# Finer-grained hand-offs between ScalarE and TensorE in the MLP tail: the `z` copy, layer 1 and layer 2

A Trainium2 kernel in raw Bass, reviewed for correctness before it was run.

## The reference

~~~python
import numpy as np
import jax
import jax.numpy as jnp
def _softmax(x, axis=-1):
    return jax.nn.softmax(x, axis=axis)
def _gelu(x):
    return jax.nn.gelu(x, approximate=True)
def _silu(x):
    return jax.nn.silu(x)
def _sigmoid(x):
    return jax.nn.sigmoid(x)
def _layernorm(x, axis=-1, eps=1e-05):
    m = jnp.mean(x, axis=axis, keepdims=True)
    v = jnp.var(x, axis=axis, keepdims=True)
    return (x - m) / jnp.sqrt(v + eps)
def _scatter_add(tgt, idx, src, axis=0):
    return tgt.at[idx].add(src)
def _segment_sum(src, seg, n):
    return jax.ops.segment_sum(src, seg, n)
kernel_name = 'mk_dlrm_tower_d1_rec_r8_0c36bf'
def setup_inputs(seed: int=0):
    np.random.seed(seed)
    _w = jnp.asarray
    def _rec_inputs():
        import jax
        import jax.numpy as jnp
        _tk = jax.random.key(seed)
        dense_ctx = jax.random.normal(jax.random.fold_in(_tk, 190), (2048, 16), jnp.float32)
        ids = jnp.stack([jax.random.randint(jax.random.fold_in(_tk, 200 + f), (2048,), 0, v, jnp.int32) for f, v in enumerate([12500, 1250, 1000, 1250, 12500, 125000, 125000, 125000, 1250, 1000, 12500, 1000, 1250, 12500, 1250, 1250])], axis=1)
        tbl_0 = 0.05 * jax.random.normal(jax.random.fold_in(_tk, 500 + 0), (12500, 16), jnp.float32)
        tbl_1 = 0.05 * jax.random.normal(jax.random.fold_in(_tk, 500 + 1), (1250, 16), jnp.float32)
        tbl_2 = 0.05 * jax.random.normal(jax.random.fold_in(_tk, 500 + 2), (1000, 16), jnp.float32)
        tbl_3 = 0.05 * jax.random.normal(jax.random.fold_in(_tk, 500 + 3), (1250, 16), jnp.float32)
        tbl_4 = 0.05 * jax.random.normal(jax.random.fold_in(_tk, 500 + 4), (12500, 16), jnp.float32)
        tbl_5 = 0.05 * jax.random.normal(jax.random.fold_in(_tk, 500 + 5), (125000, 16), jnp.float32)
        tbl_6 = 0.05 * jax.random.normal(jax.random.fold_in(_tk, 500 + 6), (125000, 16), jnp.float32)
        tbl_7 = 0.05 * jax.random.normal(jax.random.fold_in(_tk, 500 + 7), (125000, 16), jnp.float32)
        tbl_8 = 0.05 * jax.random.normal(jax.random.fold_in(_tk, 500 + 8), (1250, 16), jnp.float32)
        tbl_9 = 0.05 * jax.random.normal(jax.random.fold_in(_tk, 500 + 9), (1000, 16), jnp.float32)
        tbl_10 = 0.05 * jax.random.normal(jax.random.fold_in(_tk, 500 + 10), (12500, 16), jnp.float32)
        tbl_11 = 0.05 * jax.random.normal(jax.random.fold_in(_tk, 500 + 11), (1000, 16), jnp.float32)
        tbl_12 = 0.05 * jax.random.normal(jax.random.fold_in(_tk, 500 + 12), (1250, 16), jnp.float32)
        tbl_13 = 0.05 * jax.random.normal(jax.random.fold_in(_tk, 500 + 13), (12500, 16), jnp.float32)
        tbl_14 = 0.05 * jax.random.normal(jax.random.fold_in(_tk, 500 + 14), (1250, 16), jnp.float32)
        tbl_15 = 0.05 * jax.random.normal(jax.random.fold_in(_tk, 500 + 15), (1250, 16), jnp.float32)
        _rk = jax.random.fold_in(_tk, 7)
        r_x0 = -0.000233584 + 0.999828 * jax.random.normal(jax.random.fold_in(_rk, 101), (2048, 39, 16), jnp.float32)
        W_top1 = 0.0606339 * jax.random.normal(jax.random.fold_in(_tk, 801), (272, 512), jnp.float32)
        W_top2 = 0.0441942 * jax.random.normal(jax.random.fold_in(_tk, 802), (512, 256), jnp.float32)
        W_top3 = 0.0625 * jax.random.normal(jax.random.fold_in(_tk, 803), (256, 1), jnp.float32)
        b_top1 = jnp.zeros((512,), jnp.float32)
        b_top2 = jnp.zeros((256,), jnp.float32)
        return (dense_ctx, ids, tbl_0, tbl_1, tbl_2, tbl_3, tbl_4, tbl_5, tbl_6, tbl_7, tbl_8, tbl_9, tbl_10, tbl_11, tbl_12, tbl_13, tbl_14, tbl_15, r_x0, W_top1, b_top1, W_top2, b_top2, W_top3)
    dense_ctx, ids, tbl_0, tbl_1, tbl_2, tbl_3, tbl_4, tbl_5, tbl_6, tbl_7, tbl_8, tbl_9, tbl_10, tbl_11, tbl_12, tbl_13, tbl_14, tbl_15, r_x0, W_top1, b_top1, W_top2, b_top2, W_top3 = _rec_inputs()
    def _L0_rec_setup():
        import jax, jax.numpy as jnp
        import numpy as np
        B, S, F, D, K = (1024, 16, 39, 16, 16)
        key = jax.random.key(seed)
        k1, k2, k3, k4, k5 = jax.random.split(key, 5)
        xl = jax.random.normal(k1, (B, S, D), dtype=jnp.float32)
        x0 = jax.random.normal(k2, (B, F, D), dtype=jnp.float32)
        w = jnp.broadcast_to(jnp.eye(D, dtype=jnp.float32), (K, D, D)) + 0.02 * jax.random.normal(k3, (K, D, D), dtype=jnp.float32)
        alpha = jnp.ones((S * F, K), dtype=jnp.float32) + 0.02 * jax.random.normal(k4, (S * F, K), dtype=jnp.float32)
        hv = jnp.ones((K, D, 1), dtype=jnp.float32) + 0.02 * jax.random.normal(k5, (K, D, 1), dtype=jnp.float32)
        return {'xl': xl, 'x0': x0, 'w': w, 'alpha': alpha, 'hv': hv}
    _L0_rec_all = _L0_rec_setup()
    _L0_rec_in = {k: v for k, v in _L0_rec_all.items() if k in ('w', 'alpha', 'hv')}
    del _L0_rec_all
    return {'dense_ctx': dense_ctx, 'ids': ids, 'tbl_0': tbl_0, 'tbl_1': tbl_1, 'tbl_2': tbl_2, 'tbl_3': tbl_3, 'tbl_4': tbl_4, 'tbl_5': tbl_5, 'tbl_6': tbl_6, 'tbl_7': tbl_7, 'tbl_8': tbl_8, 'tbl_9': tbl_9, 'tbl_10': tbl_10, 'tbl_11': tbl_11, 'tbl_12': tbl_12, 'tbl_13': tbl_13, 'tbl_14': tbl_14, 'tbl_15': tbl_15, 'r_x0': r_x0, 'W_top1': W_top1, 'b_top1': b_top1, 'W_top2': W_top2, 'b_top2': b_top2, 'W_top3': W_top3, 'L0_rec_w': _L0_rec_in['w'], 'L0_rec_alpha': _L0_rec_in['alpha'], 'L0_rec_hv': _L0_rec_in['hv']}
def reference(dense_ctx, ids, tbl_0, tbl_1, tbl_2, tbl_3, tbl_4, tbl_5, tbl_6, tbl_7, tbl_8, tbl_9, tbl_10, tbl_11, tbl_12, tbl_13, tbl_14, tbl_15, r_x0, W_top1, b_top1, W_top2, b_top2, W_top3, L0_rec_w, L0_rec_alpha, L0_rec_hv):
    import jax
    import jax.numpy as jnp
    def _L0_rec_ref(xl, x0, w, alpha, hv):
        import jax, jax.numpy as jnp
        import numpy as np
        B, S, F, D, K = (1024, 16, 39, 16, 16)
        b, s, d = xl.shape
        f = x0.shape[1]
        A = jnp.repeat(x0, s, axis=1)
        Bm = jnp.repeat(xl, f, axis=2).reshape(b, s * f, d)
        out = jnp.einsum('bnh,bnd,nk,khd,kd->bkh', A, Bm, alpha, w, hv[..., 0])
        return out
    e = jnp.stack([tbl_0[ids[:, 0]], tbl_1[ids[:, 1]], tbl_2[ids[:, 2]], tbl_3[ids[:, 3]], tbl_4[ids[:, 4]], tbl_5[ids[:, 5]], tbl_6[ids[:, 6]], tbl_7[ids[:, 7]], tbl_8[ids[:, 8]], tbl_9[ids[:, 9]], tbl_10[ids[:, 10]], tbl_11[ids[:, 11]], tbl_12[ids[:, 12]], tbl_13[ids[:, 13]], tbl_14[ids[:, 14]], tbl_15[ids[:, 15]]], axis=1)
    z = _L0_rec_ref(e, r_x0, L0_rec_w, L0_rec_alpha, L0_rec_hv)
    z = z.reshape(z.shape[0], -1)
    h = jnp.concatenate([z, dense_ctx], axis=1)
    h = jnp.maximum(h @ W_top1 + b_top1, 0.0)
    h = jnp.maximum(h @ W_top2 + b_top2, 0.0)
    y = h @ W_top3
    return y
_drawn_inputs = setup_inputs
def setup_inputs(seed=0):
    import zlib
    import numpy as np
    out = dict(_drawn_inputs(seed))
    spreads = {'b_top1': (0.0, 0.1), 'b_top2': (0.0, 0.1)}
    factors = {}
    for name, (base, spread) in spreads.items():
        noise = np.random.default_rng([zlib.crc32(name.encode()), seed]).standard_normal(out[name].shape)
        drawn = base * np.exp(spread * noise) if base else spread * noise
        out[name] = jnp.asarray(drawn.astype(out[name].dtype))
    for name, factor in factors.items():
        out[name] = (out[name] * factor).astype(out[name].dtype)
    return out
~~~

## The kernel before

This version passed the check below.

~~~python
from contextlib import ExitStack
import numpy as np
import concourse.bass as bass
from concourse import mybir
F32 = mybir.dt.float32
F32R = mybir.dt.float32r
F16 = mybir.dt.float16
BF16 = mybir.dt.bfloat16
I32 = mybir.dt.int32
ALU = mybir.AluOpType
ACT = mybir.ActivationFunctionType
AX_X = mybir.AxisListType.X
P = 128
VOCAB = [12500, 1250, 1000, 1250, 12500, 125000, 125000, 125000, 1250, 1000, 12500, 1000, 1250, 12500, 1250, 1250]
B, F, H, D, K = 2048, 39, 16, 16, 16
S = len(VOCAB)
E = S * D
REP = F
BLOCK = S * D
J = 8
ONE_HOT = [2, 9, 11, 1, 3, 8, 12, 14, 15]
GATHERED = [s for s in range(S) if s not in ONE_HOT]
RC = 125
ROWS = 2 * RC
DIGITS = [VOCAB[s] // ROWS for s in ONE_HOT]
DMAX = max(DIGITS)
NSMALL = len(ONE_HOT)
COLS = [2 * q * D for q in DIGITS]
COL0 = [sum(COLS[:n]) for n in range(NSMALL)]
W = sum(COLS)
PARTS = 3
TILES = B // P
HALF, QUARTER = B // 2, B // 4
GB = 256
TPG = GB // P
GROUPS = B // GB
QT = TILES // 4
HP = H // 2
F8 = -(-F // 8)
FM = 32
MC = J // 2
NC = MC + 1
EXW = MC * P + P
XLP = (NC + 1) // 2
N1, N2 = 512, 256
DC = 16
def first_value(f):
    return BLOCK * f // REP
def spread_runs():
    runs = []
    for lo, hi in ((0, FM), (FM, F)):
        for odd in (0, 1):
            fs = list(range(lo + odd, hi, 2))
            while fs:
                n = 1
                while n < len(fs) and first_value(fs[n]) == first_value(fs[0]) + 13 * n:
                    n += 1
                n -= n > 1 and first_value(fs[n - 1]) + J > E
                width = min(J, E - first_value(fs[0]))
                runs.append((fs[0], n, first_value(fs[0]), width))
                fs = fs[n:]
    return runs
RUNS = spread_runs()
FIRST_COLS = COL0[3]
LAST_COEF_AT = (2, 4, 6, 8)
PREFETCH = 3
UNITS_AT = (0, 2, 1, 2, 1, 2, 1)
LAYER1_AT, LAYER2_AT = (0, 1), 2
def units_at(step):
    first, at = NSMALL * (step // (2 * NC) + 1), step % (2 * NC)
    if first >= 4 * NSMALL or at >= len(UNITS_AT):
        return range(0)
    return range(first + sum(UNITS_AT[:at]), first + sum(UNITS_AT[:at + 1]))
def gathered_by(g):
    return 16 * TPG * len(GATHERED) * (g // 2 + 1)
def shape_constants():
    e = np.arange(F * BLOCK).reshape(F, D, D)
    first = np.array([first_value(f) for f in range(F)])[:, None, None, None]
    slot = (e[:, :, None, :] // REP) == first + np.arange(J)[None, None, :, None]
    slot_mask = np.zeros((F8 * 8, D, P), np.float32)
    slot_mask[0:F] = slot.reshape(F, D, P)
    slot_mask = slot_mask.reshape(F8, P, P).transpose(1, 0, 2).reshape(P, F8 * P)
    slot_block = (np.arange(P)[:, None] // D == np.arange(J)[None]).astype(np.float32)
    rows = np.arange(P)
    half = np.stack([rows // FM % 2 == 0, rows // FM % 2 == 1, rows // 64 == 0, rows // 64 == 1], 1)
    low_digit = np.arange(P)[:, None] + RC * np.arange(2)
    high_digit = np.broadcast_to(np.arange(DMAX), (P, DMAX))
    return slot_mask, np.concatenate([slot_block, half, low_digit, high_digit], 1).astype(np.float32)
def dlrm_tower(nc, ids, ids_d, small_tables, tables, x0_m, x0_l, dense_t, alpha, w_hv, w1z, w1d, w2, b2, w3,
               slot_mask, masks, y):
    with ExitStack() as ctx:
        def sb(name, shape, dt=F32):
            return ctx.enter_context(nc.sbuf_tensor(name, shape, dt))
        def sem(name):
            return ctx.enter_context(nc.semaphore(name))
        ident = sb("ident", [P, P])
        warm = sb("warm", [P, 2])
        ids_sb = sb("ids_sb", [P, TILES, S], I32)
        e_all = sb("e_all", [P, TILES * E])
        spread = sb("spread", [P, 2, TPG, EXW])
        x0_main = sb("x0_main", [P, 2, HP, GB])
        x0_last = sb("x0_last", [P, 2, HP, GB])
        prod = sb("prod", [P, NC, HP, GB])
        coef = sb("coef", [P, NC, HP, 2 * K])
        z_sb = sb("z_sb", [P, 2, 2, GB])
        h1_sb = sb("h1_sb", [P, N1 // P, GB])
        h2_sb = sb("h2_sb", [P, N2 // P, GB])
        y_sb = sb("y_sb", [P, GROUPS, GB // 4])
        dense_sb = sb("dense_sb", [P, B], F32R)
        w1z_sb = sb("w1z_sb", [P, 2, N1])
        w1d_sb = sb("w1d_sb", [P, N1], F32R)
        w2_sb = sb("w2_sb", [P, N1 // P, N2])
        b2_sb = sb("b2_sb", [P, N2 // P])
        w3_sb = sb("w3_sb", [P, N2 // P])
        masks_sb = sb("masks_sb", [P, J + 6 + DMAX])
        block_sb, half_sb = masks_sb[:, 0:J], masks_sb[:, J:J + 4]
        low_sb, high_sb = masks_sb[0:RC, J + 4:J + 6], masks_sb[:, J + 6:J + 6 + DMAX]
        parts = sb("parts", [RC, PARTS, W], BF16)
        onehot = sb("onehot", [RC, NSMALL, 2, QUARTER], BF16)
        low16 = sb("low16", [P, NSMALL * TILES], F16)
        low_h = sb("low_h", [P, 2, NSMALL, QUARTER], F16)
        pick = sb("pick", [P, NSMALL * TILES, DMAX])
        picked = sb("picked", [P, 2, QT * DMAX * D])
        low_dram = nc.dram_tensor("low_dram", [4, NSMALL, QUARTER], F16, kind="Internal").ap()
        alpha_sb = sb("alpha_sb", [P, F8, K])
        w_hv_sb = sb("w_hv_sb", [P, K * H + K])
        wh_sb = sb("wh_sb", [P, K, H])
        bsum_sb = sb("bsum_sb", [P, F + 1, K])
        arena = prod[:, :, :, :].rearrange("p c h b -> p (c h b)")
        at = [0]
        def early(n):
            at[0] += n
            assert at[0] <= 3 * HP * GB
            return arena[:, at[0] - n:at[0]]
        wblock = prod[:, 3, :, :].rearrange("p h (j b) -> p (h j) b", b=H)
        wblock = wblock.rearrange("p (k j) h -> p k j h", k=K)
        blast = prod[:, 4, :, :].rearrange("p h (f j) -> p (h f) j", j=J)
        blast = blast.rearrange("p (k h f) j -> p k h f j", k=K, h=2)
        mask_sb = early(F8 * P)
        alpha_block = early(F8 * 8 * K).rearrange("p (c f k) -> p c f k", c=F8, f=8)
        table_sb = early(W)
        rest_sb = early(W)[0:RC, :]
        ids_i = early(2 * NSMALL * TILES).bitcast(I32).rearrange("p (a c) -> p a c", a=2)
        ids_f = early(2 * NSMALL * TILES).rearrange("p (a c) -> p a c", a=2)
        high = early(4 * NSMALL * TILES).rearrange("p (i a c) -> p i a c", i=2, a=2)
        dense_stage = x0_last[:, 1, :, :].rearrange("p h b -> p (h b)")
        dense_f = [dense_stage[:, a * HALF:(a + 1) * HALF] for a in range(2)]
        w1d_f = z_sb[:, 0, :, :].rearrange("p a b -> p (a b)")
        bank = [ctx.enter_context(nc.psum_tensor(f"bank{i}", [P, 512], F32)) for i in range(8)]
        z_ps = bank[0:2]
        t_ps = bank[2:4]
        h1_ps = bank[4:6]
        look_ps = bank[6:8]
        def value_bank(g, i):
            return t_ps[(XLP * g + i) % 2]
        h2_ps, y_ps = h1_ps[1], h1_ps[0]
        b_ps, c_ps, c4_ps = bank[0:2], bank[4], bank[5]
        prep_in = sem("prep_in")
        masks_in = sem("masks_in")
        coef_in = sem("coef_in")
        table_in = sem("table_in")
        mlp_in = sem("mlp_in")
        pads_done = sem("pads_done")
        dense_in = sem("dense_in")
        dense_high = sem("dense_high")
        dense_low = sem("dense_low")
        warm_ready = sem("warm_ready")
        ident_done = sem("ident_done")
        ids_in = sem("ids_in")
        digits_in = sem("digits_in")
        digit_step = sem("digit_step")
        low_ready = sem("low_ready")
        low_stored = sem("low_stored")
        low_in = [[sem(f"low_in{u}_{i}") for i in range(NSMALL // 3)] for u in range(2)]
        pick_ready = sem("pick_ready")
        wh_done = sem("wh_done")
        alpha_spread = sem("alpha_spread")
        bsum_done = sem("bsum_done")
        bsum_copied = sem("bsum_copied")
        wblock_done = sem("wblock_done")
        blast_done = sem("blast_done")
        c_done = sem("c_done")
        coef_done = sem("coef_done")
        split_step = sem("split_step")
        onehot_ready = sem("onehot_ready")
        onehot_used = sem("onehot_used")
        picked_out = sem("picked_out")
        looked_up = sem("looked_up")
        gathered = [sem(f"gathered{i}") for i in range(2)]
        main_in = [sem(f"main_in{i}") for i in range(2)]
        last_in = [sem(f"last_in{i}") for i in range(2)]
        spread_ready = sem("spread_ready")
        transposed = sem("transposed")
        product_ready = sem("product_ready")
        contracted = sem("contracted")
        z_ready = sem("z_ready")
        h1_summed = sem("h1_summed")
        h1_ready = sem("h1_ready")
        h2_summed = sem("h2_summed")
        h2_ready = sem("h2_ready")
        y_summed = sem("y_summed")
        y_ready = sem("y_ready")
        stored = sem("stored")
        PREP_LOADS, MLP_LOADS, DENSE_LOADS = 2, 4, 2
        block = ctx.enter_context(nc.Block())
        @block.sync
        def _(sp):
            sp.dma_start(ids_i, ids_d).then_inc(digits_in, 16)
            sp.dma_start(masks_sb[:, :], masks).then_inc(masks_in, 16)
            sp.dma_start(w_hv_sb[:, :], w_hv.unsqueeze(0).broadcast_to([J, D, K * H + K])).then_inc(coef_in, 16)
            sp.dma_start(alpha_sb[:, :, :], alpha.rearrange("(c p) k -> p c k", p=P)).then_inc(prep_in, 16)
            sp.dma_start(mask_sb, slot_mask).then_inc(prep_in, 16)
            sp.dma_start(table_sb, small_tables).then_inc(table_in, 16)
            def load_low(u):
                if u >= 2:
                    sp.wait_ge(onehot_ready, 2 * NSMALL * (u - 1))
                for n in range(0, NSMALL, 3):
                    sp.dma_start(low_h[:, u % 2, n:n + 3, :].rearrange("p n b -> p (n b)"),
                                 low_dram[u, n:n + 3, :].rearrange("n b -> (n b)").unsqueeze(0).broadcast_to(
                                     [P, 3 * QUARTER])).then_inc(low_in[u % 2][n // 3], 16)
            sp.wait_ge(low_stored, 16)
            load_low(0)
            def load_main(g, p):
                for j in range(2):
                    sp.dma_start(x0_main[64 * j:64 * j + 2 * FM, p, :, :], x0_m[g]).then_inc(main_in[p], 16)
            def load_last(g, p):
                sp.dma_start(x0_last[:, p, :, :], x0_l[g].unsqueeze(1).broadcast_to(
                    [2 * 8, J, HP * GB])).then_inc(last_in[p], 16)
            sp.dma_start(dense_stage, dense_t).then_inc(dense_in, 16)
            sp.dma_start(w1d_f, w1d).then_inc(dense_in, 16)
            load_main(0, 0)
            load_low(1)
            load_last(0, 0)
            load_main(1, 1)
            sp.dma_start(w1z_sb[:, :, :], w1z.rearrange("(a p) n -> p a n", p=P)).then_inc(mlp_in, 16)
            sp.dma_start(w2_sb[:, :, :], w2.rearrange("(a p) n -> p a n", p=P)).then_inc(mlp_in, 16)
            sp.dma_start(w3_sb[:, :], w3).then_inc(mlp_in, 16)
            sp.wait_ge(dense_low, 4)
            load_last(1, 1)
            for g in range(2, GROUPS):
                sp.wait_ge(product_ready, NC * (g - 2) + MC)
                if g % 2 == 0 and g // 2 + 1 < 4:
                    load_low(g // 2 + 1)
                load_main(g, g % 2)
                sp.wait_ge(product_ready, NC * (g - 1))
                load_last(g, g % 2)
            sp.wait_ge(y_ready, GROUPS)
            sp.dma_start(y.rearrange("(g q b) a -> q g (b a)", g=GROUPS, q=4), y_sb[0:97:32, :, :]).then_inc(stored, 16)
            sp.wait_ge(stored, 16)
        @block.gpsimd
        def _(pool):
            pool.dma_start(ids_sb[:, :, :], ids).then_inc(ids_in, 16)
            pool.memset(ident[:, :], 0.0).then_inc(ident_done, 1)
            pool.wait_ge(ident_done, 1)
            pool.affine_select(out=ident[:, :], in_=ident[:, :], compare_op=ALU.not_equal, fill=1.0, base=0,
                               pattern=[[-1, P]], channel_multiplier=1).then_inc(ident_done, 1)
            pool.wait_ge(ids_in, 16)
            for g in range(GROUPS):
                if g >= 2:
                    pool.wait_ge(gathered[g % 2], gathered_by(g - 2))
                for t in range(g * TPG, (g + 1) * TPG):
                    for s in GATHERED:
                        pool.indirect_dma_start(
                            out=e_all[:, t * E + s * D:t * E + (s + 1) * D], out_offset=None,
                            in_=tables[s], in_offset=bass.IndirectOffsetOnAxis(ap=ids_sb[:, t, s:s + 1], axis=0),
                        ).then_inc(gathered[g % 2], 16)
        @block.scalar
        def _(act):
            act.wait_ge(warm_ready, 1)
            act.activation(warm[:, 1:2], warm[:, 0:1], ACT.Copy)
            act.dma_start(b2_sb[:, :], b2).then_inc(mlp_in, 16)
            def spread_weights():
                act.wait_ge(wh_done, 1)
                act.wait_ge(masks_in, 16)
                for j in range(J):
                    last = act.activation(wblock[:, :, j, :], wh_sb[:, :, :], ACT.Copy, scale=block_sb[:, j:j + 1])
                last.then_inc(wblock_done, 1)
            def spread_sums():
                act.wait_ge(bsum_done, 1)
                act.activation(bsum_sb[:, FM:FM + 8, :], b_ps[1][:, 0:8 * K].rearrange("p (f k) -> p f k", k=K),
                               ACT.Copy).then_inc(bsum_copied, 1)
                act.activation(bsum_sb[:, 0:FM, :], b_ps[0][:, :].rearrange("p (f k) -> p f k", k=K),
                               ACT.Copy).then_inc(bsum_copied, 1)
                act.wait_ge(bsum_copied, 1)
                for j in range(J):
                    last = act.activation(
                        blast[:, :, :, :, j],
                        bsum_sb[:, FM:FM + 8, :].rearrange("p f k -> p k f").unsqueeze(2).broadcast_to([P, K, 2, 8]),
                        ACT.Copy, scale=block_sb[:, j:j + 1])
                last.then_inc(blast_done, 1)
            def copy_coef():
                act.wait_ge(c_done, 2)
                for h in range(2):
                    act.activation(coef[:, 0:MC, :, h * K:(h + 1) * K].rearrange("p c a k -> p (c a) k"),
                                   c_ps[:, :].rearrange("p (k c) -> p c k", k=K), ACT.Copy, scale=half_sb[:, h:h + 1])
                    last = act.activation(coef[:, MC, :, h * K:(h + 1) * K],
                                          c4_ps[:, 0:K * H].rearrange("p (k a h) -> p h a k", k=K, h=2)[:, h],
                                          ACT.Copy, scale=half_sb[:, 2 + h:3 + h])
                last.then_inc(coef_done, 1)
            act.wait_ge(low_ready, 1)
            act.dma_start(low_dram.rearrange("u n b -> (u n b)").rearrange("(p c) -> p c", p=P), low16[:, :]).then_inc(low_stored, 16)
            spread_weights()
            spread_sums()
            def round_dense():
                act.wait_ge(dense_in, 16 * DENSE_LOADS)
                for a in range(2):
                    act.activation(dense_sb[:, a * HALF:(a + 1) * HALF], dense_f[a], ACT.Copy).then_inc(dense_high, 1)
                act.activation(w1d_sb[:, :], w1d_f, ACT.Copy).then_inc(dense_high, 1)
            def spread_group(g, p):
                act.wait_ge(gathered[p], gathered_by(g))
                act.wait_ge(looked_up, NSMALL * (g // 2 + 1))
                last = None
                for f0, count, i0, width in RUNS:
                    for odd in range(2):
                        src = window(g, i0, count, width)
                        if f0 < FM:
                            dst = spread[:, p, :, 0:MC * P].rearrange("p t (j h f) -> p t j h f", j=J, h=2)[
                                :, :, 0:width, odd, f0:f0 + 2 * count - 1:2]
                        else:
                            dst = spread[:, p, :, MC * P:EXW].rearrange("p t (h f j) -> p t h f j", h=2, f=8)[
                                :, :, odd, f0 - FM:f0 - FM + 2 * count - 1:2, 0:width].rearrange("p t f j -> p t j f")
                        last = act.activation(dst, src, ACT.Copy)
                last.then_inc(spread_ready, 1)
            def window(g, i0, count, width):
                first = e_all[:, g * TPG * E + i0:g * TPG * E + i0 + 1]
                return bass.AP(first.tensor, first.offset, [list(first.ap[0]), [E, TPG], [1, width], [13, count]])
            def relu1(m, i):
                act.wait_ge(h1_summed, 2 * m + (i + 1))
                act.activation(h1_sb[:, 2 * i:2 * i + 2, :],
                               h1_ps[i][:, :].rearrange("p (a b) -> p a b", a=2), ACT.Relu).then_inc(h1_ready, 1)
            def relu2(m):
                act.wait_ge(h2_summed, m + 1)
                if m == 0:
                    act.wait_ge(mlp_in, 16 * MLP_LOADS)
                for a in range(2):
                    act.activation(h2_sb[:, a, :], h2_ps[:, a * GB:(a + 1) * GB], ACT.Relu,
                                   bias=b2_sb[:, a:a + 1]).then_inc(h2_ready, 1)
            def copy_y(m):
                act.wait_ge(y_summed, m + 1)
                act.activation(y_sb[:, m, :], y_ps[:, 0:GB // 4], ACT.Copy).then_inc(y_ready, 1)
            def copy_z(g, p):
                act.wait_ge(contracted, NC * (g + 1))
                if g == 0:
                    act.wait_ge(dense_low, 4)
                act.activation(z_sb[:, p, :, :], z_ps[p][:, :].rearrange("p (a b) -> p a b", a=2),
                               ACT.Copy).then_inc(z_ready, 1)
            round_dense()
            act.wait_ge(pads_done, 1)
            spread_group(0, 0)
            copy_coef()
            for g in range(GROUPS):
                p = g % 2
                for c in range(NC):
                    for i in range(2):
                        if g > 0 and c == LAYER1_AT[i]:
                            relu1(g - 1, i)
                if g < GROUPS - 1:
                    spread_group(g + 1, 1 - p)
                if g > 0:
                    relu2(g - 1)
                    copy_y(g - 1)
                copy_z(g, p)
            for i in range(2):
                relu1(GROUPS - 1, i)
            relu2(GROUPS - 1)
            copy_y(GROUPS - 1)
        @block.vector
        def _(dve):
            dve.memset(warm[:, 0:1], 0.0).then_inc(warm_ready, 1)
            def split_dense():
                dve.wait_ge(dense_high, 3)
                for a in range(2):
                    cols = slice(a * HALF, (a + 1) * HALF)
                    dve.tensor_tensor(dense_sb[64:P, cols], dense_f[a][64:P, :], dense_sb[64:P, cols],
                                      ALU.subtract).then_inc(dense_low, 1)
                for q in (32, 96):
                    dve.tensor_tensor(w1d_sb[q:q + 32, :], w1d_f[q:q + 32, :], w1d_sb[q:q + 32, :],
                                      ALU.subtract).then_inc(dense_low, 1)
            def find_digits():
                dve.wait_ge(digits_in, 16)
                dve.tensor_copy(ids_f, ids_i).then_inc(digit_step, 1)
                dve.wait_ge(digit_step, 1)
                dve.tensor_scalar(high[:, 1, :, :], ids_f, float(ROWS), None, ALU.is_ge).then_inc(digit_step, 1)
                for q in range(2, DMAX):
                    dve.wait_ge(digit_step, q)
                    dve.scalar_tensor_tensor(high[:, q % 2, :, :], ids_f, float(ROWS * q), high[:, 1 - q % 2, :, :],
                                             ALU.is_ge, ALU.add).then_inc(digit_step, 1)
                dve.wait_ge(digit_step, DMAX)
                dve.scalar_tensor_tensor(low16[:, :], high[:, 1 - DMAX % 2, 0, :], float(-ROWS), ids_f[:, 0, :], ALU.mult,
                                         ALU.add).then_inc(low_ready, 1)
            def make_pick():
                dve.wait_ge(masks_in, 16)
                dve.tensor_tensor(pick[:, :, :], high[:, 1 - DMAX % 2, 1, :].unsqueeze(2).broadcast_to([P, NSMALL * TILES, DMAX]),
                                  high_sb.unsqueeze(1).broadcast_to([P, NSMALL * TILES, DMAX]),
                                  ALU.is_equal).then_inc(pick_ready, 1)
            def split_tables(part, cols):
                rows, rest = table_sb[0:RC, cols], rest_sb[:, cols]
                dve.tensor_copy(parts[:, 0, cols], rows).then_inc(split_step, 1)
                dve.wait_ge(split_step, 4 * part + 1)
                dve.tensor_tensor(rest, rows, parts[:, 0, cols], ALU.subtract).then_inc(split_step, 1)
                dve.wait_ge(split_step, 4 * part + 2)
                dve.tensor_copy(parts[:, 1, cols], rest).then_inc(split_step, 1)
                dve.wait_ge(split_step, 4 * part + 3)
                dve.tensor_tensor(parts[:, 2, cols], rest, parts[:, 1, cols], ALU.subtract).then_inc(split_step, 1)
            def spread_alpha():
                dve.wait_ge(prep_in, 16 * PREP_LOADS)
                dve.tensor_tensor(alpha_block, alpha_sb[:, :, :].unsqueeze(2).broadcast_to([P, F8, 8, K]),
                                  block_sb.unsqueeze(1).unsqueeze(3).broadcast_to([P, F8, 8, K]),
                                  ALU.mult).then_inc(alpha_spread, 1)
            def multiply_weights():
                dve.wait_ge(coef_in, 16)
                dve.tensor_tensor(wh_sb[:, :, :], w_hv_sb[:, 0:K * H].rearrange("p (k h) -> p k h", k=K),
                                  w_hv_sb[:, K * H:].unsqueeze(2).broadcast_to([P, K, H]), ALU.mult).then_inc(wh_done, 1)
            def make_onehot(i):
                n, u = i % NSMALL, i // NSMALL
                dve.wait_ge(low_in[u % 2][n // 3], 16 * (u // 2 + 1))
                if u > 0:
                    dve.wait_ge(onehot_used, i - NSMALL + 1)
                for c in range(2):
                    dve.tensor_scalar(onehot[:, n, c, :], low_h[0:RC, u % 2, n, :], low_sb[:, c:c + 1], None,
                                      ALU.is_equal).then_inc(onehot_ready, 1)
            def pick_rows(i):
                n, u = i % NSMALL, i // NSMALL
                q, s = DIGITS[n], ONE_HOT[n]
                dve.wait_ge(onehot_used, i + 1)
                if i >= 2:
                    dve.wait_ge(looked_up, i - 1)
                found = picked[:, i % 2, 0:QT * q * D].rearrange("p (t d q) -> p t d q", t=QT, q=q)
                at = n * TILES + u * QT
                dve.tensor_tensor(found, look_ps[i % 2][:, 0:QT * q * D].rearrange("p (t d q) -> p t d q", t=QT, q=q),
                                  pick[:, at:at + QT, 0:q].unsqueeze(2).broadcast_to([P, QT, D, q]),
                                  ALU.mult).then_inc(picked_out, 1)
                dve.wait_ge(picked_out, i + 1)
                dve.tensor_reduce(
                    e_all[:, :].rearrange("p (t i) -> p t i", i=E)[:, u * QT:(u + 1) * QT, s * D:(s + 1) * D],
                    found, AX_X, ALU.add).then_inc(looked_up, 1)
            find_digits()
            pads = spread[:, :, :, MC * P:EXW].rearrange("p a t (h c) -> p (a t) h c", h=2)
            dve.memset(pads[:, :, :, (F - FM) * J - 1:64], 0.0).then_inc(pads_done, 1)
            multiply_weights()
            spread_alpha()
            make_pick()
            dve.wait_ge(table_in, 16)
            split_tables(0, slice(0, FIRST_COLS))
            dve.wait_ge(split_step, 4)
            for n in range(PREFETCH):
                make_onehot(n)
            split_tables(1, slice(FIRST_COLS, W))
            dve.wait_ge(pick_ready, 1)
            dve.wait_ge(low_ready, 1)
            for n in range(NSMALL):
                pick_rows(n)
                if n + PREFETCH < NSMALL:
                    make_onehot(n + PREFETCH)
            split_dense()
            for i in units_at(0):
                make_onehot(i)
            dve.wait_ge(bsum_done, 1)
            for g in range(GROUPS):
                p = g % 2
                dve.wait_ge(main_in[p], 32 * (g // 2 + 1))
                for c in range(NC):
                    if c == MC:
                        dve.wait_ge(last_in[p], 16 * (g // 2 + 1))
                    dve.wait_ge(transposed, XLP * g + (c // 2 + 1))
                    if g > 0:
                        dve.wait_ge(contracted, NC * (g - 1) + (c + 1))
                    if g == 0 and c == 3:
                        dve.wait_ge(c_done, 2)
                    x0 = x0_main if c < MC else x0_last
                    dve.tensor_tensor(prod[:, c, :, :], x0[:, p, :, :],
                                      value_bank(g, c // 2)[:, c % 2 * GB:(c % 2 + 1) * GB].unsqueeze(1).broadcast_to(
                                          [P, HP, GB]), ALU.mult).then_inc(product_ready, 1)
                    for i in units_at(NC * g + c):
                        pick_rows(i)
                    for i in units_at(NC * g + c + 1):
                        make_onehot(i)
        @block.tensor
        def _(pe):
            def sum_alpha():
                pe.wait_ge(prep_in, 16 * PREP_LOADS)
                pe.wait_ge(alpha_spread, 1)
                for c in range(F8):
                    last = pe.matmul(b_ps[c // 4][:, c % 4 * P:(c % 4 + 1) * P], mask_sb[:, c * P:(c + 1) * P],
                                     alpha_block[:, c, :, :].rearrange("p f k -> p (f k)"), start=True, stop=True)
                last.then_inc(bsum_done, 1)
            def main_coef(k):
                for j in range(2):
                    for odd in range(2):
                        row = 64 * j + 32 * odd
                        last = pe.matmul(c_ps[row:row + FM, k * MC * HP:(k + 1) * MC * HP], bsum_sb[:, 0:FM, k],
                                         wblock[:, k, j::2, odd::2], start=True, stop=True)
                if k == K - 1:
                    last.then_inc(c_done, 1)
            def last_coef(k):
                last = pe.matmul(c4_ps[:, k * H:(k + 1) * H], blast[:, k, :, :, :].rearrange("p h f j -> p (h f j)"),
                                 wh_sb[:, k, :], start=True, stop=True)
                if k == K - 1:
                    last.then_inc(c_done, 1)
            def look_up(i):
                n, u = i % NSMALL, i // NSMALL
                w = DIGITS[n] * D
                if i >= 2:
                    pe.wait_ge(picked_out, i - 1)
                pe.wait_ge(onehot_ready, 2 * (i + 1))
                for t in range(QT):
                    at = t * P
                    for c in range(2):
                        for part in range(PARTS):
                            col = COL0[n] + c * w
                            last = pe.matmul(look_ps[i % 2][:, t * w:(t + 1) * w], onehot[:, n, c, at:at + P],
                                             parts[:, part, col:col + w], start=(t == 0 and c == 0 and part == 0),
                                             stop=(c == 1 and part == PARTS - 1), skip_group_check=True)
                last.then_inc(onehot_used, 1)
            sum_alpha()
            pe.wait_ge(bsum_copied, 2)
            pe.wait_ge(wblock_done, 1)
            for k in range(K):
                main_coef(k)
            pe.wait_ge(split_step, 4)
            made = 0
            for n in range(NSMALL):
                if n == 3:
                    pe.wait_ge(split_step, 8)
                look_up(n)
                if n in LAST_COEF_AT:
                    pe.wait_ge(blast_done, 1)
                    for k in range(made, made + K // len(LAST_COEF_AT)):
                        last_coef(k)
                    made += K // len(LAST_COEF_AT)
            def transpose_values(g, i):
                p = g % 2
                if i == 0:
                    pe.wait_ge(spread_ready, g + 1)
                if i == 2:
                    pe.wait_ge(product_ready, NC * g + 2)
                elif g > 0:
                    pe.wait_ge(product_ready, NC * (g - 1) + (MC, NC)[i])
                for c in range(2 * i, min(2 * i + 2, NC)):
                    for t in range(TPG):
                        col = c % 2 * GB + t * P
                        last = pe.transpose(value_bank(g, i)[:, col:col + P],
                                            spread[:, p, t, c * P:(c + 1) * P], ident[:, :])
                last.then_inc(transposed, 1)
            def contract(g, p, c):
                pe.wait_ge(product_ready, NC * g + (c + 1))
                for a in range(2):
                    for q in range(4):
                        last = pe.matmul(z_ps[p][32 * q:32 * q + 32, a * GB:(a + 1) * GB], coef[:, c, 4 * a + q, :],
                                         prod[:, c, 4 * a + q, :], start=(c == 0 and a == 0), stop=(c == NC - 1),
                                         skip_group_check=True)
                last.then_inc(contracted, 1)
            def layer1(m, p, i):
                if m > 0 and i == 0:
                    pe.wait_ge(y_ready, m)
                out = [h1_ps[i][:, a * GB:(a + 1) * GB] for a in range(2)]
                cols = [slice((2 * i + a) * P, (2 * i + a + 1) * P) for a in range(2)]
                if m == 0 and i == 0:
                    pe.wait_ge(dense_low, 4)
                    pe.wait_ge(mlp_in, 16 * MLP_LOADS)
                for a in range(2):
                    pe.matmul(out[a], w1d_sb[:, cols[a]], dense_sb[:, m * GB:(m + 1) * GB], start=(a == 0), stop=False,
                              skip_group_check=True)
                if i == 0:
                    pe.wait_ge(z_ready, m + 1)
                for a in range(2):
                    for k in range(2):
                        last = pe.matmul(out[a], w1z_sb[:, k, cols[a]], z_sb[:, p, k, :], start=False, stop=(k == 1),
                                         skip_group_check=True)
                last.then_inc(h1_summed, 1)
            def layer2(m):
                out = [h2_ps[:, a * GB:(a + 1) * GB] for a in range(2)]
                cols = [slice(a * P, (a + 1) * P) for a in range(2)]
                pe.wait_ge(h1_ready, 2 * m + 2)
                for a in range(2):
                    for c in range(N1 // P):
                        last = pe.matmul(out[a], w2_sb[:, c, cols[a]], h1_sb[:, c, :], start=(c == 0),
                                         stop=(c == N1 // P - 1))
                last.then_inc(h2_summed, 1)
            def layer3(m):
                pe.wait_ge(h2_ready, 2 * m + 2)
                for a in range(2):
                    for q in range(4):
                        last = pe.matmul(y_ps[32 * q:32 * q + 1, 0:GB // 4], w3_sb[:, a:a + 1],
                                         h2_sb[:, a, q * (GB // 4):(q + 1) * (GB // 4)], start=(a == 0), stop=(a == 1))
                last.then_inc(y_summed, 1)
            pe.wait_ge(ident_done, 2)
            transpose_values(0, 0)
            transpose_values(0, 1)
            pe.wait_ge(coef_done, 1)
            for g in range(GROUPS):
                p = g % 2
                for c in range(NC):
                    for i in units_at(NC * g + c):
                        look_up(i)
                    contract(g, p, c)
                    if c == 1:
                        transpose_values(g, 2)
                    for i in range(2):
                        if g > 0 and c == LAYER1_AT[i]:
                            layer1(g - 1, 1 - p, i)
                    if g > 0 and c == LAYER2_AT:
                        layer2(g - 1)
                    if g < GROUPS - 1 and c >= MC - 1:
                        transpose_values(g + 1, c - (MC - 1))
                if g > 0:
                    layer3(g - 1)
            m, p = GROUPS - 1, (GROUPS - 1) % 2
            layer1(m, p, 0)
            layer1(m, p, 1)
            layer2(m)
            layer3(m)
def kernel(dense_ctx, ids, r_x0, W_top1, b_top1, W_top2, b_top2, W_top3, L0_rec_w, L0_rec_alpha, L0_rec_hv, **tables):
    import numpy as _np
    import concourse.bacc as _bacc
    from concourse import mybir as _mybir
    from concourse.bass_utils import run_bass_kernel_spmd as _run
    flat = lambda a: _np.ascontiguousarray(_np.asarray(a))
    ids, w1, hv = flat(ids), flat(W_top1), flat(L0_rec_hv)
    slot_mask, masks = shape_constants()
    x0 = _np.zeros((B, FM + 8, H), _np.float32)
    x0[:, 0:F] = flat(r_x0)
    x0 = x0.reshape(GROUPS, GB, FM + 8, HP, 2).transpose(0, 4, 2, 3, 1)
    small = _np.concatenate([flat(tables[f"tbl_{s}"]).reshape(q, 2, RC, D).transpose(2, 1, 3, 0).reshape(RC, -1)
                             for s, q in zip(ONE_HOT, DIGITS)], 1)
    hot = ids[:, ONE_HOT]
    rows_to = lambda a, n: _np.concatenate([a, _np.zeros((n - a.shape[0],) + a.shape[1:], a.dtype)], 0)
    arrays = {
        "ids": flat(ids.reshape(TILES, P, S).transpose(1, 0, 2)),
        "ids_d": flat(_np.stack([hot.T.reshape(NSMALL, 4, QUARTER).transpose(1, 0, 2).reshape(P, NSMALL * TILES),
                                 hot.reshape(TILES, P, NSMALL).transpose(1, 2, 0).reshape(P, NSMALL * TILES)], 1)),
        **{f"tbl_{s}": flat(tables[f"tbl_{s}"]) for s in GATHERED},
        "x0_m": flat(x0[:, :, 0:FM]).reshape(GROUPS, 2 * FM, HP * GB),
        "x0_l": flat(x0[:, :, FM:FM + 8]).reshape(GROUPS, 2 * 8, HP * GB),
        "small_tables": rows_to(small, P),
        "dense_t": _np.tile(rows_to(_np.concatenate([flat(dense_ctx).T, _np.ones((1, B), _np.float32)], 0), 32), (4, 1)),
        "alpha": _np.concatenate([flat(L0_rec_alpha), _np.zeros(((8 * F8 - F) * S, K), _np.float32)], 0),
        "w_hv": _np.concatenate([flat(L0_rec_w).transpose(2, 0, 1).reshape(D, K * H), hv[:, :, 0].T], 1),
        "w1z": flat(w1[:K * H].reshape(K, H, N1).transpose(1, 0, 2).reshape(K * H, N1)),
        "w1d": _np.tile(rows_to(_np.concatenate([w1[K * H:], flat(b_top1)[None]], 0), 32), (4, 1)),
        "w2": flat(W_top2),
        "b2": flat(flat(b_top2).reshape(2, P).T),
        "w3": flat(flat(W_top3).reshape(2, P).T),
        "slot_mask": slot_mask,
        "masks": masks,
    }
    nc = _bacc.Bacc("TRN2", target_bir_lowering=False, num_devices=1)
    aps = {n: nc.dram_tensor(n, a.shape, _mybir.dt.from_np(a.dtype), kind="ExternalInput").ap() for n, a in arrays.items()}
    table_aps = {s: aps.pop(f"tbl_{s}") for s in GATHERED}
    y = nc.dram_tensor("y", (B, 1), _mybir.dt.float32, kind="ExternalOutput").ap()
    dlrm_tower(nc, tables=table_aps, y=y, **aps)
    return _run(nc, [arrays], core_ids=[0]).results[0]["y"]
~~~

## The change

The change lets TensorE begin layer 2, and the `z` part of layer 1, as soon as the first half of its input is in SBUF. `copy_z` becomes two activations that each bump `z_ready`, and layer 1 runs with the contraction half `k` outermost, waiting for each half separately. Layer 2 runs with the contraction chunk `c` outermost, so chunks 0 and 1 need only the first `relu1`. The two output halves share one PSUM bank, so only the first matmul there carries `start`.

~~~diff
--- before.py
+++ after.py
@@ -341,10 +341,10 @@
             def copy_z(g, p):
                 act.wait_ge(contracted, NC * (g + 1))
                 if g == 0:
                     act.wait_ge(dense_low, 4)
-                act.activation(z_sb[:, p, :, :], z_ps[p][:, :].rearrange("p (a b) -> p a b", a=2),
-                               ACT.Copy).then_inc(z_ready, 1)
+                for a in range(2):
+                    act.activation(z_sb[:, p, a, :], z_ps[p][:, a * GB:(a + 1) * GB], ACT.Copy).then_inc(z_ready, 1)
             round_dense()
             act.wait_ge(pads_done, 1)
             spread_group(0, 0)
             copy_coef()
@@ -560,23 +560,24 @@
                     pe.wait_ge(mlp_in, 16 * MLP_LOADS)
                 for a in range(2):
                     pe.matmul(out[a], w1d_sb[:, cols[a]], dense_sb[:, m * GB:(m + 1) * GB], start=(a == 0), stop=False,
                               skip_group_check=True)
-                if i == 0:
-                    pe.wait_ge(z_ready, m + 1)
-                for a in range(2):
-                    for k in range(2):
+                for k in range(2):
+                    if i == 0:
+                        pe.wait_ge(z_ready, 2 * m + k + 1)
+                    for a in range(2):
                         last = pe.matmul(out[a], w1z_sb[:, k, cols[a]], z_sb[:, p, k, :], start=False, stop=(k == 1),
                                          skip_group_check=True)
                 last.then_inc(h1_summed, 1)
             def layer2(m):
                 out = [h2_ps[:, a * GB:(a + 1) * GB] for a in range(2)]
                 cols = [slice(a * P, (a + 1) * P) for a in range(2)]
-                pe.wait_ge(h1_ready, 2 * m + 2)
-                for a in range(2):
-                    for c in range(N1 // P):
-                        last = pe.matmul(out[a], w2_sb[:, c, cols[a]], h1_sb[:, c, :], start=(c == 0),
-                                         stop=(c == N1 // P - 1))
+                for c in range(N1 // P):
+                    if c % 2 == 0:
+                        pe.wait_ge(h1_ready, 2 * m + c // 2 + 1)
+                    for a in range(2):
+                        last = pe.matmul(out[a], w2_sb[:, c, cols[a]], h1_sb[:, c, :], start=(c == 0 and a == 0),
+                                         stop=(c == N1 // P - 1), skip_group_check=True)
                 last.then_inc(h2_summed, 1)
             def layer3(m):
                 pe.wait_ge(h2_ready, 2 * m + 2)
                 for a in range(2):
~~~

## The check

The check is the build for the chip, then a run in the instruction-level simulator with its race detector on. The run must end, and the outputs must be finite and agree with the reference within bounds. The ways it can end:

A. it passes
B. a data race: two accesses to the same memory (SBUF, PSUM or DRAM) that nothing orders, a PSUM bank conflict among them
C. a semaphore race: a wait that different increments can meet, or an increment or clear that is not ordered with a wait and can change what the wait sees
D. deadlock or hang: instructions wait on each other for ever, whether the build finds the cycle, the simulator stops, or the run times out
E. NaN or inf turns up in an output or on the way
F. wrong values: finite, but they differ from the reference by more than the check allows
G. a read of memory that was never written or still holds another tile's data, or an access out of bounds
H. the build refuses the kernel: no space, an operand or instruction that the hardware rules do not allow, or a check of the builder such as low-precision accumulation
I. the chip stops the program with an error

## The review, before the run

**Layer 2's output bank (least trust).** The declarations contain `h2_ps, y_ps = h1_ps[1], h1_ps[0]`, and the change leaves that line alone. Layer 2 therefore accumulates into the same bank that holds the second half of layer 1's sums.

- Reader: `relu1(m, 1)` on ScalarE reads all 512 columns of `h1_ps[1]`, then raises `h1_ready` to 2m+2.
- Writer: `layer2(m)` on TensorE, whose first matmul (c=0, a=0, `start`) writes columns 0–255 of that bank, followed by a=1 on columns 256–511.
- Old order: `pe.wait_ge(h1_ready, 2 * m + 2)` stood before every layer 2 matmul. It covered both the data in `h1_sb` and the release of the bank.
- New order: at c=0 the wait is `2 * m + c // 2 + 1` = 2m+1. Only `relu1(m, 0)` is needed to meet it, and that reads `h1_ps[0]`. The wait for 2m+2 comes at c=2, after four matmuls have already written the bank.

**Does anything else order the two?** In the loop, between `layer1(g-1, 1-p, 1)` at c=1 and `layer2(g-1)` at c=2, TensorE passes only the look-up waits (`picked_out`, `onehot_ready`) and `product_ready` inside `contract`.

All of these come from VectorE. Its own waits there are `transposed`, `contracted`, `main_in`, `low_in`, `onehot_used` and `looked_up`, and none of them follows `relu1(g-1, 1)`. The next ScalarE signal TensorE waits for is `spread_ready`, in `transpose_values(g+1, 0)` at c=3, which is too late.

In the final tail even those waits are missing. `layer1(7, p, 1)` is followed directly by `layer2(7)`. `relu1(7, 1)` may start only at `h1_summed` 16, the completion of `layer1(7, p, 1)`. TensorE needs only `h1_ready` 15 to begin overwriting, so the read and the writes can fall together.

This is a write-after-read race on a PSUM bank, first possible at m=0 in group 1. The Trainium skill's PSUM page says that TensorE writing a bank and quadrant while ScalarE reads it is a collision, even on disjoint columns. The values would also suffer: `relu1(m, 1)` could pick up layer 2 partial sums as `h1`.

**`z_ready`.** There are two in-order increments per group from ScalarE. The waits are 2m+1 for k=0 and 2m+2 for k=1, and the last is 16 against 16 increments. `layer1(m, p, 1)` follows on the same queue. Safe.

**`z_sb` halves.** TensorE reads `z_sb[:, p, 0, :]` while ScalarE writes `z_sb[:, p, 1, :]`, which are disjoint. Reuse two groups later follows `relu1(g-1, 1)`, whose `h1_summed` wait comes after all of `layer1(g-2)`. The `w1d_f` alias is still guarded by `dense_low` 4. Safe.

**`z_ps`.** `contract(g+2)` overwrites bank p after `layer1(g)` has waited for 2g+2, so both copies are finished. The second copy overlaps TensorE work only in other banks. Safe.

**Layer 1 accumulation.** Only the a=0 dense matmul has `start`, and both dense matmuls still come first. Swapping `k` and `a` only interleaves disjoint columns. Safe.

**Layer 2 flags.** `start=(c == 0 and a == 0)` clears the bank's bits once, a=1 then overwrites, and later chunks add. This is the first-matmul-only idiom in the skill's PSUM page, so the flags are right.

**`h1_sb` data.** Chunks 0 and 1 come from `relu1(m, 0)`, and chunks 2 and 3 from `relu1(m, 1)`. As data dependencies, the new waits suffice.

**`y_ps` and layer 1 reuse.** `layer3` waits for `h2_ready` 2m+2. The next `layer1` waits for `y_ready` m+1, which follows `relu2` and `copy_y` on ScalarE. Safe.

**Deadlock.** The new waits ask for no more than the old ones and `relu1` does not depend on layer 2, so no cycle appears. Shapes and dtypes are unchanged.

Chances: A 3%, B 91%, C 2%, D 1%, E 0%, F 2%, G 0%, H 1%, I 0%.

Forecast: B

## The result

The version failed with a data race.

~~~text
PsumBankConflict: PSUM bank conflict (core 0): Activation READ(bank5) and the earlier PE WRITE(bank5) both use PSUM bank 5, partitions 0-31, and nothing orders them: the earlier instruction is PE instruction #616 and engine Activation is only synchronized with PE instructions through #605. Two engines may not access one 2048-byte PSUM bank within the same 32-partition quadrant at the same time, reads included and whether or not their bytes overlap (here partitions 0-127 on PE and 0-127 on Activation): the bank is one single-ported RAM per partition and the hardware does not arbitrate. On trn2 the NEFF runs to completion and NRT reports TRAINIUM_NC_ERROR_TYPE_PSUM_COLLISION (NRT_EXEC_COMPLETED_WITH_ERR, code 1004), a colliding read can return corrupted data and a colliding Activation or DVE write is mostly dropped; measured for every pairing of a PE write, an Activation read or write and a DVE read or write in one block, clean across quadrants and across banks. Order the two with a semaphore wait, or put them on different banks. (neuron-cc's scheduler fences such pairs, in a pass concourse does not run; Tile serializes the accesses to each PSUM bank.)
Prior Instruction I-1923 :  PE Matmult out=[dt.float32@bank5_set:[[512, 128], [1, 256]]] in=[dt.float32@h1_sb_set+256:[[1024, 128], [1, 256]], dt.float32@w2_sb_set+256:[[1024, 128], [1, 128]]] start_tensor_calc=False stop_tensor_calc=False tile_size=(128, 128) tile_position=(0, 0) 
Current Instruction I-551 : ACT Activation wait:S[h1_summed]>=2 out=[dt.float32@h1_sb_set+512:[[1024, 128], [1, 512]]] in=[dt.float32@bank5_set:[[512, 128], [1, 512]], 0, 1, 0] func=ActivationFunctionType.Relu  update:S[h1_ready]++1
~~~

## The repair

A later version passed the same check. Against the failing version:

~~~diff
--- before.py
+++ after.py
@@ -153,7 +153,7 @@
         look_ps = bank[6:8]
         def value_bank(g, i):
             return t_ps[(XLP * g + i) % 2]
-        h2_ps, y_ps = h1_ps[1], h1_ps[0]
+        h2_ps, y_ps = h1_ps[0], h1_ps[1]
         b_ps, c_ps, c4_ps = bank[0:2], bank[4], bank[5]
         prep_in = sem("prep_in")
         masks_in = sem("masks_in")
~~~

## Why

**The fault.** The kernel keeps layer 2's sums in a bank that layer 1 also uses: `h2_ps, y_ps = h1_ps[1], h1_ps[0]`. With `h1_ps = bank[4:6]`, `h2_ps` is bank 5, the bank that `relu1(m, 1)` reads.

The earlier version waited `pe.wait_ge(h1_ready, 2 * m + 2)` before any layer 2 matmul. That wait did two jobs. It said that all of `h1_sb` was written, and it said that `relu1(m, 1)` had finished reading bank 5.

The change replaced it with `pe.wait_ge(h1_ready, 2 * m + c // 2 + 1)`. At c=0 this asks for 2m+1, which `relu1(m, 0)` alone provides. The data for chunks 0 and 1 is then ready, but nothing says that bank 5 is free.

**The message, counted out.**

- The Activation waits `S[h1_summed]>=2` and writes `h1_sb_set+512`. That is `relu1` with m=0 and i=1, since 2·0+2 = 2 and chunk 2 starts at 2·256 = 512.
- The PE matmul reads `h1_sb_set+256` and `w2_sb_set+256` and writes the first 256 columns of bank 5. That is layer 2 with c=1, a=0. It is m=0, because `layer2(1)` would need `h1_ready` 3, and `relu1(0, 1)` had not yet given 2.
- `h1_summed` 2 is raised by the last matmul of `layer1(0, ..., 1)`, in group 1 at c=1. At c=2, `units_at(7)` is empty, so eight matmuls of `contract` follow, then layer 2's (c=0, a=0), (c=0, a=1) and (c=1, a=0). That is the eleventh matmul, and 616 − 605 = 11. The count assumes one instruction per matmul and no separate instruction for a wait.

So Activation's latest link to PE at that point is the end of layer 1, and PE's wait for `h1_ready` 1 does not cover the second ReLU.

**The repair.** It swaps the two names: `h2_ps, y_ps = h1_ps[0], h1_ps[1]`. Layer 2 now writes bank 4. Its last reader before that is `relu1(m, 0)`, whose completion is what `h1_ready` 2m+1 signals. While `relu1(m, 1)` reads bank 5, layer 2 works in the other bank.

Bank 5 is next written by `layer3(m)`, after `h2_ready` 2m+2. ScalarE reaches `relu2` only after `relu1(m, 1)`, and layer 2 itself waits for 2m+2 at c=2. The next `layer1` writes both banks after `y_ready`, which follows `relu2` and `copy_y`.

Every hand-over of banks 4 and 5 between the two engines is ordered by an existing wait, so this is a cure, and it keeps the early start. Restoring the single wait for 2m+2 before c=0 should also order the bank, at the cost of that start (not run).

**Lines that have nothing to do with it.** The split `copy_z`, the `z_ready` counts, layer 1's swapped loops and layer 2's `start=(c == 0 and a == 0)` are all unchanged in the version that passed.

**Not settled.** The run reports one conflict, in group 1. The same missing order in later groups and in the final tail is read from the code. No run shows the values that the failing version would have produced.

## On a chip

Yes, it could do harm. The Trainium skill's PSUM page says that a TensorE write and a ScalarE read of one bank and quadrant at the same time raise a collision error (status 1004) and can return wrong data, and the code shows that layer 2 could also overwrite layer 1 sums before `relu1(m, 1)` has read them. Whether the two overlap in a given run depends on timing, and no chip run is shown.

## The review in hindsight

The review was right in letter, cause and place. The deciding step was to look up the alias `h2_ps, y_ps = h1_ps[1], h1_ps[0]`, which the diff does not touch, and to ask what else the removed wait had guarded: "It covered both the data in `h1_sb` and the release of the bank." It then put numbers to the new wait (2m+1 at c=0) and closed off other routes of ordering through VectorE, `spread_ready` and the tail. Its "first possible at m=0 in group 1" is the trip that the message shows.

It also kept apart two questions that are easily merged. Under "`h1_sb` data" it found the new waits sufficient for the data, while the bank remained unguarded. The waits and flags behind the parts it called safe stand unchanged in the version that passed, though the repair moves `y_ps` to bank 5. No flaw that bears on the outcome shows: its list of VectorE's waits omits `picked_out`, which VectorE raises itself.

## What to carry to other kernels

When a wait is weakened or moved later so that a consumer can start on half its input, list everything the old wait ordered: the data it delivered, and also the release of the buffer that the consumer writes. Resolve every alias of that output buffer, including in lines the change does not touch, and find its last reader. In PSUM, judge by bank and quadrant rather than by columns. If an alias is free to choose, consider the bank whose reader the early wait already covers, and then recheck every later use of both banks.
